# A change to a kernel

A Trainium2 kernel in raw Bass. Each change is traced through the code before it is run; then its result is given, and at the end why.

## The inputs

The reference program's inputs, by name, type and shape:

~~~text
x: float32 [100000, 96]
src: int32 [50000]
dst: int32 [50000]
edge_attr_32: float32 [50000, 32]
edge_attr_96: float32 [50000, 96]
L0_gnn_mW1: float32 [128, 96]
L0_gnn_mb1: float32 [96]
L0_gnn_mW2: float32 [96, 96]
L0_gnn_mb2: float32 [96]
L0_gnn_gW1: float32 [128, 96]
L0_gnn_gb1: float32 [96]
L0_gnn_gW2: float32 [96, 1]
L0_gnn_gb2: float32 [1]
L0_gnn_uW1: float32 [192, 96]
L0_gnn_ub1: float32 [96]
L0_gnn_uW2: float32 [96, 96]
L0_gnn_ub2: float32 [96]
L0_gnn_ln_g: float32 [96]
L0_gnn_ln_b: float32 [96]
L1_gnn_Wm1: float32 [192, 96]
L1_gnn_bm1: float32 [96]
L1_gnn_Wm2: float32 [96, 96]
L1_gnn_bm2: float32 [96]
L1_gnn_Wu1: float32 [192, 96]
L1_gnn_bu1: float32 [96]
L1_gnn_Wu2: float32 [96, 96]
L1_gnn_bu2: float32 [96]
L2_gnn_W: float32 [96, 96]
L2_gnn_b: float32 [96]
L3_gnn_W0: float32 [96, 96]
L3_gnn_b0: float32 [96]
L3_gnn_W1: float32 [96, 96]
L3_gnn_b1: float32 [96]
L3_gnn_W2: float32 [96, 96]
L3_gnn_b2: float32 [96]
~~~

## The kernel

This version passes the check below. Parts that the changes do not touch are left out, as marked.

~~~python
from contextlib import ExitStack
import concourse.bass as bass
from concourse import mybir
F32 = mybir.dt.float32
F16 = mybir.dt.float16
I32 = mybir.dt.int32
ALU = mybir.AluOpType
ACT = mybir.ActivationFunctionType
P = 128
D = 96
DA = 32
N = 100000
E = 50000
G = 4
GE = G * P
EG = 98
ET = EG * G
E_PAD = EG * GE
NG = (N + GE - 1) // GE
UNROLL = 6
GI = 2
HI, LO = 98, 1024
# ... lines 23 to 25 left out
GUESS = float(0x5F1FFFF9)
NEWTON = 2.38924456
SCALE = 0.703952253
CUBE = (-3 / 8 * SCALE ** 5, 10 / 8 * SCALE ** 3, -15 / 8 * SCALE)
ROOT = 12
# ... lines 31 to 33 left out
    def __init__(self, sem, base=0):
        self.sem, self.base = sem, base
def need(eng, count, value):
    sem, base = (count.sem, count.base) if isinstance(count, Count) else (count, 0)
    if not isinstance(value, int) or value > 0:
        eng.wait_ge(sem, value + base)
class Group:
    def __init__(self, turn, c):
        self.turn, self.c = turn, c
        self.j = c if turn is None else turn * UNROLL + c
    def shift(self, by):
        return Group(self.turn, self.c + by)
    def at(self, slots):
        return self.c % slots
# ... lines 48 to 57 left out
def pipelined(eng, n, stages):
    most = max(stage[1] for stage in stages)
    last = max([n + most] + [stage[2] for stage in stages if len(stage) > 2])
    first = (most + 2 * UNROLL - 1) // UNROLL * UNROLL
    turns = (n - 1 - first) // UNROLL
    def step(g):
        for stage, lag, *always in stages:
            if g.turn is not None or (always and g.c < always[0]) or (not always and 0 <= g.c - lag < n):
                stage(g.shift(-lag))
    for i in range(first):
        step(Group(None, i))
    with eng.Fori(0, turns) as turn:
        for c in range(UNROLL):
            step(Group(turn, first + c))
    for i in range(first + turns * UNROLL, last):
        step(Group(None, i))
def build(nc, a, out):
    with ExitStack() as ctx:
        def sb(name, shape, dt=F32):
            return ctx.enter_context(nc.sbuf_tensor(name, shape, dt))
        def sem(name):
            return ctx.enter_context(nc.semaphore(name))
        def dram(name, shape, dt=F32):
# ... lines 81 to 84 left out
        t1 = dram("t1", (E_PAD + N, D))
        t2 = dram("t2", (E_PAD + N + E_PAD, D))
# ... lines 87 to 89 left out
        before = sb("before", [HI, HI])
# ... lines 91 to 100 left out
        wm1 = sb("wm1", [D, 2, D])
# ... lines 102 to 106 left out
        bias = sb("bias", [D, 5])
        rows = sb("rows", [P, 5, D])
# ... lines 109 to 122 left out
        row_dst = sb("row_dst", [P, ET])
        row_src3 = sb("row_src3", [P, ET])
        row_srcc = sb("row_srcc", [P, ET])
# ... lines 126 to 132 stand in the diff
        home = sb("home", [HI, LO])
        has = sb("has", [HI, LO])
        off = sb("off", [HI, 1])
        info = sb("info", [HI, LO, 2])
        idx = sb("idx", [P, 6, 2, G], I32)
        idx_out = sb("idx_out", [P, 3, G], I32)
# ... lines 139 to 144 stand in the diff
        mv = sb("mv", [P, 3, 3, G, 2])
        var = sb("var", [P, 3 * G])
# ... lines 147 to 152 left out
        rstd = sb("rstd", [P, 3, 3, G])
        nmr = sb("nmr", [P, 3, 3, G])
# ... lines 155 to 161 stand in the diff
        v1 = g1
        gate = sb("gate", [P, 2, 2, G])
# ... lines 164 to 168 left out
        dst_row = sb("dst_row", [P, 3, GE + 1], I32)
        drop = sb("drop", [P, 3, G, D])
# ... lines 171 to 176 stand in the diff
        blk = xn[0:LB, 0:4, :, :].rearrange("p s c d -> p (s c d)").rearrange("p (k b e) -> p k b e", k=3, b=4)
        xo = sb("xo", [P, 3, G, D])
        oo = sb("oo", [P, 3, G, D])
        bank = [ctx.enter_context(nc.psum_tensor(f"bank{i}", [P, 512], F32)) for i in range(8)]
# ... lines 181 to 194 left out
        table_step = sem("table_step")
# ... lines 196 to 199 left out
        nd_made = sem("nd_made")
        ns_made = sem("ns_made")
        dve_turn = sem("dve_turn")
# ... lines 203 to 205 left out
        def Phase(tag, n, counts, slots, own=(), after=None):
            made = {}
            for name in counts:
                made[name] = Count(sem(f"{tag}_{name}")) if after is None else \
                    Count(after[name].sem, after[name].base + after["n"] * after["counts"][name])
            for name, (many, dmas) in slots.items():
                made[name] = []
                for s in range(many):
                    if after is None:
                        made[name].append(Count(sem(f"{tag}_{name}{s}")))
                        continue
                    extra = 16 if name == "attr" and s == (EG - 1) % many else 0
                    last = after[name][s]
                    base = last.base + ended(after["n"], many, s, after["slots"][name][1]) + extra
                    made[name].append(Count(last.sem, base))
# ... lines 221 to 228 stand in the diff
                   dict(xs=(6, G), xd=(6, G), attr=(3, 1), dst=(3, 1), x_out=(3, 1)), ["root0"])
        e1 = Phase("edge", EG, dict(e0["counts"], msg=1, upd=1, xb=0), e0["slots"], ["root1"], after=e0)
        e0["root"], e1["root"] = e0["root0"], e1["root1"]
# ... lines 232 to 253 left out
        def _(sp):
# ... lines 255 to 287 left out
            for k, name in enumerate(("L0_gnn_ln_g", "L0_gnn_ln_b", "L3_gnn_b0", "L3_gnn_b1", "L3_gnn_b2")):
                load(rows[:, k, :], a[name].partition_broadcast(P))
            sp.wait_ge(weights_in, 16 * n_weights[0])
# ... lines 291 to 307 stand in the diff
                sp.sem_inc(sp_turn, 1)
                sp.dma_start(node_view(t1, node_start(g.j) + E_PAD), xn[:, g.at(6), :, :])\
                    .then_inc(dn["x1_out"][g.at(6)].sem, 16)
            def dense_store_x2(g):
                need(sp, dn["fin"], g.j + 1)
                sp.sem_inc(sp_turn, 1)
# ... lines 314 to 317 left out
                    need(sp, dn["o_out"][before.at(3)], landed(before, 3))
                sp.sem_inc(sp_turn, 1)
# ... lines 320 to 326 stand in the diff
                def edge_load(g):
                    s = g.at(3)
                    if ph is e0:
                        need(sp, ph["tr"], g.j - 2)
                        sp.sem_inc(sp_turn, 1)
                    else:
                        need(sp, ph["msg"], g.j - 2)
                        sp.sem_inc(sp_turn, 1)
                    need(sp, ph["same"], 2 * (g.j - 2))
                    sp.sem_inc(sp_turn, 1)
                    first = g.j * GE
                    if is_last_group(g, EG):
                        full = (E - first) // P
                        rest = E - first - full * P
                        sp.dma_start(into[:, s, 0:full, :], attr[first:first + full * P, :]
                                     .rearrange("(c p) d -> p c d", p=P)).then_inc(ph["attr"][s].sem, 16)
                        sp.dma_start(into[0:rest, s, full, :], attr[E - rest:E, :]).then_inc(ph["attr"][s].sem, 16)
                    else:
                        sp.dma_start(into[:, s, :, :], edge_view(attr, first)).then_inc(ph["attr"][s].sem, 16)
                    sp.dma_start(dst_row[:, s, :], dstp[bass.ds(first, GE + 1)].partition_broadcast(P))\
                        .then_inc(ph["dst"][s].sem, 16)
                def edge_store(g):
                    need(sp, ph["upd"], last * (g.j + 1))
                    sp.sem_inc(sp_turn, 1)
# ... lines 351 to 357 stand in the diff
                    source = e1 if k == 0 else conv[0]
                    for s in range(3):
                        need(sp, source["x_out"][s], ended(EG, 3, s))
                if k == 0:
                    need(sp, e1["upd"], EG)
                def conv_load(g):
                    need(sp, ph["same"], 2 * (g.j - 2))
                    if k in (0, 3):
                        sp.sem_inc(sp_turn, 1)
                        need(sp, ph["upd"], 2 * (g.j - 5))
                    sp.sem_inc(sp_turn, 1)
                    sp.dma_start(dst_row[:, g.at(3), :], dstp[bass.ds(g.j * GE, GE + 1)].partition_broadcast(P))\
                        .then_inc(ph["dst"][g.at(3)].sem, 16)
                    if k in (0, 3):
                        first = g.j * GE + (E_PAD + N if k == 3 else 0)
                        sp.dma_start(xd[:, g.at(6), :, :], edge_view(t2, first)).then_inc(ph["res"][g.at(6)].sem, 16)
                def conv_store(g):
                    need(sp, ph["upd"], 2 * (g.j + 1))
                    sp.sem_inc(sp_turn, 1)
# ... lines 377 to 388 left out
        def _(pool):
# ... lines 390 to 394 left out
            nc.gpsimd.affine_select(out=before[:], in_=before[:], compare_op=ALU.is_ge, fill=1.0, base=0,
                                    pattern=[[-1, HI]], channel_multiplier=1).then_inc(consts, 1)
            nc.gpsimd.iota(iota_lo_i[:], pattern=[[1, LO]], base=0, channel_multiplier=0).then_inc(consts, 1)
            nc.gpsimd.iota(iota_hi_i[:], pattern=[[1, P]], base=0, channel_multiplier=0).then_inc(consts, 1)
            nc.gpsimd.iota(home_i[:], pattern=[[1, LO]], base=E_PAD, channel_multiplier=LO).then_inc(consts, 1)
            def gather(into, table, indices, done):
# ... lines 401 to 412 stand in the diff
            def info_gather(g):
                need(pool, dn["kept"], g.j - 2)
                need(pool, dn["idx"], g.j + 1)
                pool.sem_inc(pool_turn, 1)
                for which in range(2):
                    for c in range(GI):
                        gather(got[:, g.at(3), which, c, :], info_d[:, :], idx[:, g.at(6), which, c:c + 1],
                               dn["got"][g.at(3)])
            def wide(row):
# ... lines 422 to 428 stand in the diff
            def dense_oo(g):
                need(pool, dn["fin"], g.j + 1)
                need(pool, dn["o_out"][g.at(3)], freed(g, 3))
# ... lines 432 to 438 stand in the diff
                        need(pool, dn["x1_out"][s], ended(NG, 6, s))
# ... lines 440 to 446 stand in the diff
                def edge_gather(g):
                    need(pool, ph["norm"], g.j - 5)
# ... lines 449 to 453 left out
                    pool.sem_inc(pool_turn, 1)
# ... lines 455 to 458 left out
                def edge_xb(g):
                    need(pool, ph["xd"][g.at(6)], landed(g, 6, G))
                    need(pool, ph["upd"], 5 * (g.j - 5))
# ... lines 462 to 468 stand in the diff
                    if k == 0:
                        need(pool, dn["x2_out"][s], ended(NG, 3, s))
# ... lines 471 to 478 left out
                def conv_gather(g):
                    need(pool, ph["h"], g.j - 5)
                    need(pool, ph["idx"], g.j + 1)
                    pool.sem_inc(pool_turn, 1)
                    for c in range(G):
                        gather(xs[:, g.at(6), c, :], t[:, :], idx[:, g.at(6), 0, c:c + 1], ph["xs"][g.at(6)])
                def scatter(g):
                    need(pool, ph["upd"], 2 * (g.j + 1))
                    pool.sem_inc(pool_turn, 1)
# ... lines 488 to 492 left out
                def conv_root(g):
# ... lines 494 to 498 left out
                    pool.sem_inc(pool_turn, 1)
                    nc.gpsimd.tensor_tensor(rstd[:, g.at(3), 0, :], mve[:, g.at(3), :],
# ... lines 501 to 509 stand in the diff
            def normed(into, x, b, q):
                for c in range(G):
                    ins = nc.scalar.activation(into[:, c, :], x[:, c, :], ACT.Relu, bias=nmr[:, b, q, c:c + 1],
                                               scale=rstd[:, b, q, c:c + 1])
# ... lines 514 to 525 stand in the diff
                nc.scalar.activation(hdT[:, g.at(2), :], bank[0][0:D, :], ACT.Copy).then_inc(dn["r1"].sem, 1)
            def gelu1(g):
                need(act, dn["z1"], g.j + 1)
                need(act, dn["u1"], g.j - 1)
                nc.scalar.activation(u1[0:D, g.at(2), :], bank[1][0:D, :], ACT.Gelu, bias=bias[:, 2:3])\
                    .then_inc(dn["g1"].sem, 1)
            def evac2(g):
                need(act, dn["t2"], g.j + 1)
                need(act, dn["z2"], g.j - 1)
                nc.scalar.activation(hsT[0:D, g.at(2), :], bank[3][0:D, :], ACT.Copy).then_inc(dn["r2"].sem, 1)
            def relu2(g):
                need(act, dn["z2"], g.j + 1)
                need(act, dn["u2"], g.j - 1)
# ... lines 539 to 545 stand in the diff
                    b = g.shift(2).at(3)
                    need(act, ph["root"], ROOT * (g.j + 2 + 1))
# ... lines 548 to 551 left out
                    normed(hd[:, g.at(6), :, :], xd[:, g.at(6), :, :], b, 1).then_inc(ph["norm"].sem, 1)
                def evac(g):
# ... lines 554 to 561 stand in the diff
                    if first:
                        nc.scalar.activation(m1[0:D, g.at(2), :], bank[2][0:D, :], ACT.Gelu, bias=bias[:, 0:1])
# ... lines 564 to 568 left out
                def message(g):
# ... lines 570 to 578 left out
                    for c in range(G):
                        ins = nc.scalar.activation(msg[:, g.at(2), c, 0:D], mg[:, c, 0:D], ACT.Copy,
                                                   scale=gate[:, g.at(2), 1, c:c + 1])
                    ins.then_inc(ph["msg"].sem, 1)
                def update_act(g):
                    need(act, ph["z"], g.j + 1)
# ... lines 585 to 591 stand in the diff
                    need(act, ph["seg"], g.j - 1)
                    if k == 0:
                        need(act, ph["nmr"], g.j + 1)
                        normed(msg[:, g.at(2), :, 0:D], xs[:, g.at(6), :, :], b, 0).then_inc(ph["h"].sem, 1)
# ... lines 596 to 600 left out
                    for c in range(G):
                        if k == 1:
                            ins = nc.scalar.activation(msg[:, g.at(2), c, 0:D], xs[:, g.at(6), c, :], ACT.Relu,
                                                       bias=scaled[:, b, 1, c:c + 1], scale=scaled[:, b, 0, c:c + 1])
                        else:
                            ins = nc.scalar.activation(msg[:, g.at(2), c, 0:D], xs[:, g.at(6), c, :], ACT.Relu,
                                                       scale=now[:, g.at(6), 0, c:c + 1])
# ... lines 608 to 612 left out
        def _(pe):
# ... lines 614 to 622 left out
            def count(g):
# ... lines 624 to 632 left out
            pe.wait_ge(table_step, 2)
            nc.tensor.matmul(bank[5][0:HI, 0:1], before[:], cum[:, LO - 1:LO], start=True, stop=True)\
                .then_inc(offs, 1)
            def products(into, w, x, done):
                nc.tensor.matmul(into, w, x, start=True, stop=True).then_inc(done.sem, 1)
            def tr1(g):
# ... lines 639 to 642 left out
                ins.then_inc(dn["t1"].sem, 1)
            def z1(g):
                need(pe, dn["r1"], g.j + 1)
                need(pe, dn["g1"], g.j)
# ... lines 647 to 653 stand in the diff
                ins.then_inc(dn["u1"].sem, 1)
            def tr2(g):
# ... lines 656 to 659 left out
                ins.then_inc(dn["t2"].sem, 1)
            def z2(g):
# ... lines 662 to 664 left out
            def out2(g):
# ... lines 666 to 669 left out
                                           wu2[:], start=True, stop=True)
                ins.then_inc(dn["u2"].sem, 1)
# ... lines 672 to 678 stand in the diff
                def tr(g):
                    w = P if first else D
# ... lines 681 to 688 left out
                    ins.then_inc(ph["tr"].sem, 1)
                def hid(g):
                    need(pe, ph["trr"], g.j + 1)
                    need(pe, ph["act"], g.j)
                    if first:
                        nc.tensor.matmul(bank[2][0:D, :], mw1[:], hsT[:, g.at(2), :], start=True, stop=True)
# ... lines 695 to 701 stand in the diff
                    need(pe, ph["msg"], 3 * g.j if first else g.j)
                    mg = tok(bank[4], D + 1)
# ... lines 704 to 710 left out
                def seg(g):
# ... lines 712 to 717 left out
                    ins.then_inc(ph["seg"].sem, 1)
                def upd_z(g):
# ... lines 720 to 726 stand in the diff
                    need(pe, ph["g"], g.j + 1)
                    need(pe, ph["upd"], 5 * (g.j - 1) + 1 if first else g.j)
                    for c in range(G):
                        ins = nc.tensor.matmul(tok(bank[7])[:, c, :], u1[:, g.at(2), c * P:(c + 1) * P],
# ... lines 731 to 737 stand in the diff
            for k, ph in enumerate(conv):
                m = D + 1 if k == 0 else D
                def seg(g):
# ... lines 741 to 746 left out
                    ins.then_inc(ph["seg"].sem, 1)
# ... lines 748 to 757 left out
        def _(dve):
# ... lines 759 to 802 left out
            def one_hot(g):
                need(dve, counted, g.j - 1)
                dve.sem_inc(dve_turn, 1)
# ... lines 806 to 811 left out
            dve.wait_ge(counted, ET)
# ... lines 813 to 816 left out
            nc.vector.memset(has[:], 1.0).then_inc(table_step, 1)
            dve.wait_ge(table_step, 1)
            nc.vector.tensor_tensor_scan(cum[:], has[:], degi[:], 0.0, ALU.mult, ALU.add).then_inc(table_step, 1)
            dve.wait_ge(offs, 1)
            nc.vector.tensor_copy(off[:], bank[5][0:HI, 0:1])
            nc.vector.tensor_scalar(has[:], degi[:], 0.0, None, ALU.is_gt).then_inc(table_step, 1)
            dve.wait_ge(table_step, 3)
            nc.vector.tensor_scalar(cum[:], cum[:], off[:, 0:1], -1.0, ALU.add, ALU.add).then_inc(table_step, 1)
            dve.wait_ge(table_step, 4)
            nc.vector.tensor_tensor(cum[:], cum[:], home[:], ALU.subtract).then_inc(table_step, 1)
            dve.wait_ge(table_step, 5)
# ... lines 828 to 833 stand in the diff
                for c in range(G):
                    ins = nc.vector.bn_stats(stats[:, q, c, :], x[:, c, :])
                ins.then_inc(step.sem, 1)
                need(dve, step, at + 1)
                dve.sem_inc(dve_turn, 1)
                for c in range(G):
                    ins = nc.vector.bn_aggr(into[:, c, :], stats[:, q, c, :])
                ins.then_inc(step.sem, 1)
                need(dve, step, at + 2)
                dve.sem_inc(dve_turn, 1)
            def roots_of(ph, readers):
                def roots(g):
# ... lines 846 to 849 left out
                    v.tensor_scalar(var[:], mv[:, b, :, :, 1].rearrange("p q c -> p (q c)"), EPS, None, ALU.add)\
                        .then_inc(ph["root"].sem, 1)
                    need(dve, ph["root"], at + 1)
                    v.tensor_single_scalar(half[:], var[:].bitcast(I32), 1, ALU.arith_shift_right)\
                        .then_inc(ph["root"].sem, 1)
                    need(dve, ph["root"], at + 2)
                    v.tensor_scalar(guess[:].bitcast(I32), half[:], -1.0, GUESS, ALU.mult, ALU.add)\
                        .then_inc(ph["root"].sem, 1)
                    need(dve, ph["root"], at + 3)
                    v.tensor_tensor(sq[:, 0, :], guess[:], guess[:], ALU.mult).then_inc(ph["root"].sem, 1)
                    need(dve, ph["root"], at + 4)
                    v.tensor_tensor(res[:, 0, :], sq[:, 0, :], var[:], ALU.mult).then_inc(ph["root"].sem, 1)
                    need(dve, ph["root"], at + 5)
                    v.scalar_tensor_tensor(out=root1[:], in0=res[:, 0, :], scalar=-NEWTON, in1=guess[:],
                                           op0=ALU.add, op1=ALU.mult).then_inc(ph["root"].sem, 1)
                    need(dve, ph["root"], at + 6)
                    v.tensor_tensor(sq[:, 1, :], root1[:], root1[:], ALU.mult).then_inc(ph["root"].sem, 1)
                    need(dve, ph["root"], at + 7)
                    v.tensor_tensor(res[:, 1, :], sq[:, 1, :], var[:], ALU.mult).then_inc(ph["root"].sem, 1)
                    need(dve, ph["root"], at + 8)
                    v.tensor_scalar(sq[:, 0, :], res[:, 1, :], CUBE[0], CUBE[1], ALU.mult, ALU.add)\
                        .then_inc(ph["root"].sem, 1)
                    need(dve, ph["root"], at + 9)
                    v.tensor_tensor(sq[:, 1, :], sq[:, 0, :], res[:, 1, :], ALU.mult).then_inc(ph["root"].sem, 1)
                    need(dve, ph["root"], at + 10)
                    r = rstd[:, b, :, :].rearrange("p q c -> p (q c)")
                    v.scalar_tensor_tensor(out=r, in0=sq[:, 1, :], scalar=CUBE[2], in1=root1[:],
                                           op0=ALU.add, op1=ALU.mult).then_inc(ph["root"].sem, 1)
                    need(dve, ph["root"], at + 11)
                    v.scalar_tensor_tensor(out=nmr[:, b, :, :].rearrange("p q c -> p (q c)"),
                                           in0=mv[:, b, :, :, 0].rearrange("p q c -> p (q c)"), scalar=-1.0, in1=r,
                                           op0=ALU.mult, op1=ALU.mult).then_inc(ph["root"].sem, 1)
                return roots
            def wide(row):
                return row.unsqueeze(1).broadcast_to([P, G, D])
            def dense_moments(g):
# ... lines 886 to 896 stand in the diff
                dve.sem_inc(dve_turn, 1)
                for c in range(G):
                    ins = nc.vector.scalar_tensor_tensor(out=yg[:, g.at(2), c, :], in0=y[:, g.at(2), c, :],
                                                         scalar=mv[:, b, q, c, 0:1], in1=rows[:, 0, :],
                                                         op0=ALU.subtract, op1=ALU.mult)
                ins.then_inc(ph["upd"].sem, 1)
                need(dve, ph["upd"], per * g.j + 4)
                for c in range(G):
                    ins = nc.vector.scalar_tensor_tensor(out=into[:, c, :], in0=yg[:, g.at(2), c, :],
                                                         scalar=rstd[:, b, q, c:c + 1], in1=shifted[:, c, :],
                                                         op0=ALU.mult, op1=ALU.add)
                ins.then_inc(ph["upd"].sem, 1)
# ... lines 909 to 923 stand in the diff
                need(dve, dn["oo"], g.j - 2)
                dve.sem_inc(dve_turn, 1)
                nc.vector.tensor_tensor(xo[:, g.at(3), :, :], xn[:, g.at(6), :, :], tok(bank[5 + 2 * g.at(2)]), ALU.add)\
                    .then_inc(dn["fin"].sem, 1)
            def info_idx(g):
                need(dve, dn["got"][g.at(3)], freed(g, 3, 2 * GI))
                dve.sem_inc(dve_turn, 1)
                nc.vector.tensor_copy(idx[:, g.at(6), 0, 0:GI], src_at[:, bass.ds(g.j * GI, GI)])
                nc.vector.tensor_copy(idx[:, g.at(6), 1, 0:GI], dst_at[:, bass.ds(g.j * GI, GI)])\
                    .then_inc(dn["idx"].sem, 1)
            def info_keep(g):
                need(dve, dn["got"][g.at(3)], landed(g, 3, 2 * GI))
                dve.sem_inc(dve_turn, 1)
                nc.vector.tensor_copy(row_src[:, bass.ds(g.j * GI, GI)], got[:, g.at(3), 0, :, 0])
                nc.vector.tensor_copy(ns[:, bass.ds(g.j * GI, GI)], got[:, g.at(3), 0, :, 1])
# ... lines 939 to 948 stand in the diff
            need(dve, dn["oo"], NG)
            need(dve, dn["kept"], NG)
# ... lines 951 to 955 left out
            nc.vector.tensor_tensor(row_src3[:], row_src[:], in_tab[:], ALU.add).then_inc(idx_step, 1)
            dve.wait_ge(idx_step, 3)
            def match_of(ph):
                def match(g):
                    s = g.at(3)
                    need(dve, ph["dst"][s], landed(g, 3))
                    need(dve, ph["seg"], g.j - 2)
                    need(dve, ph["agg"], G * (g.j - 2))
                    dve.sem_inc(dve_turn, 1)
                    here = dst_row[:, s, 1:1 + GE].rearrange("p (c e) -> p c e", e=P)
                    nc.vector.tensor_tensor(
                        same[:, s, :, :], here,
                        cols[:, 1, bass.ds(g.j * G, G)].unsqueeze(2).broadcast_to([P, G, P]),
                        ALU.is_equal).then_inc(ph["same"].sem, 1)
                    nc.vector.tensor_tensor(
                        goes_on[:, s, :, :], here,
                        dst_row[:, s, 0:GE].rearrange("p (c e) -> p c e", e=P)[:, :, 0:1].broadcast_to([P, G, P]),
                        ALU.is_equal).then_inc(ph["same"].sem, 1)
                return match
            def sums_of(ph, b, m, done):
                def sums(g):
# ... lines 977 to 990 left out
            for ph in (e0, e1):
                first = ph is e0
                def take_idx(g):
# ... lines 994 to 998 left out
                    nc.vector.tensor_copy(idx[:, s, 1, :], (dst_at if first else row_dst)[:, bass.ds(g.j * G, G)])\
                        .then_inc(ph["idx"].sem, 1)
                def edge_moments(g):
# ... lines 1002 to 1004 left out
                    dve.sem_inc(dve_turn, 1)
# ... lines 1006 to 1008 left out
                    ins.then_inc(ph["mom"].sem, 1)
                    need(dve, ph["mom"], 2 * g.j + 1)
                    dve.sem_inc(dve_turn, 1)
# ... lines 1012 to 1014 left out
                    ins.then_inc(ph["mom"].sem, 1)
                    need(dve, ph["mom"], 2 * g.j + 2)
                def times_drop(g):
# ... lines 1018 to 1020 left out
                    nc.vector.tensor_tensor(msg[:, g.at(2), :, 0:D], tok(bank[4], D + 1)[:, :, 0:D],
                                            drop[:, g.at(3), :, :], ALU.mult).then_inc(ph["msg"].sem, 1)
# ... lines 1023 to 1034 stand in the diff
                        .then_inc(ph["upd"].sem, 1)
                def read_rows(g):
                    return ((ph["norm"], g.j - 4 if g.turn is not None else min(g.j - 4, EG)),)
                if not first:
                    for s in range(3):
                        need(dve, e0["x_out"][s], ended(EG, 3, s))
# ... lines 1041 to 1049 stand in the diff
                pipelined(dve, EG, stages)
                need(dve, ph["z"], EG)
                need(dve, ph["norm"], EG)
            for k, ph in enumerate(conv):
# ... lines 1054 to 1058 left out
                nc.vector.memset(aggT[:, 2, GE - 1:GE], 0.0).then_inc(idx_step, 1)
                dve.wait_ge(idx_step, 5 + k)
                def take_idx(g):
# ... lines 1062 to 1065 left out
                    dve.sem_inc(dve_turn, 1)
# ... lines 1067 to 1069 left out
                    nc.vector.tensor_copy(idx[:, s, 0, :], where[:, bass.ds(g.j * G, G)]).then_inc(ph["idx"].sem, 1)
# ... lines 1071 to 1085 left out
                        .then_inc(ph["nmr"].sem, 1)
# ... lines 1087 to 1105 left out
                        nc.vector.tensor_copy(deg[:, bass.ds(g.j * G, G)], u[:, :, D]).then_inc(ph["upd"].sem, 1)
# ... lines 1107 to 1111 left out
                        ins.then_inc(ph["upd"].sem, 1)
# ... lines 1113 to 1119 left out
                        ins.then_inc(ph["upd"].sem, 2)
                        return
                    ins.then_inc(ph["upd"].sem, 1)
# ... lines 1123 to 1126 left out
                        .then_inc(ph["upd"].sem, 1)
                sums = sums_of(ph, lambda g: bank[g.at(2)], m, ph["u"])
                if k >= 2:
                    stages = [(match_of(ph), 2), (sums, 3), (finish, 4)]
                else:
                    stages = [(minus_mean, 3)] + ([(times_ns, 3)] if k == 1 else []) + \
                        [(row_moments, 2), (match_of(ph), 2), (sums, 4), (finish, 5)]
# ... lines 1134 to 1140 stand in the diff
        'L1_gnn_Wm1', 'L1_gnn_bm1', 'L1_gnn_Wm2', 'L1_gnn_bm2', 'L1_gnn_Wu1', 'L1_gnn_bu1', 'L1_gnn_Wu2',
        'L1_gnn_bu2', 'L2_gnn_W', 'L2_gnn_b', 'L3_gnn_W0', 'L3_gnn_b0', 'L3_gnn_W1', 'L3_gnn_b1',
# ... lines 1143 to 1159 left out
~~~

## The check

Each version is built for the chip and then run in the instruction-level simulator with its race detector on. The run must end, and the outputs must be finite and agree with the reference within bounds. A version can fail by a data race, a semaphore race, a deadlock, NaN or inf, wrong values, a read of memory that it has not written, or a refusal by the build. The simulator fills memory that was never written with NaN and refuses most reads of bytes that still belong to an earlier tile.

## Change 1, to the kernel above

~~~diff
--- before.py
+++ after.py
@@ -126,7 +126,6 @@
         ns = sb("ns", [P, ET])
         nd = sb("nd", [P, ET])
         hot_hi = sb("hot_hi", [P, 2, 2, P], F16)
-        hot_lo = sb("hot_lo", [P, 2, 2, LO], F16)
         degi = sb("degi", [HI, LO])
         deg = sb("deg", [P, ET])
         cum = sb("cum", [HI, LO])
@@ -139,6 +138,8 @@
         got = sb("got", [P, 3, 2, GI, 2])
         xs = sb("xs", [P, 6, G, D])
         xd = sb("xd", [P, 6, G, D])
+        hot_lo = xd[:].rearrange("p s c d -> p (s c d)")[:, 0:2 * LO].bitcast(F16)\
+            .rearrange("p (s w n) -> p s w n", s=2, w=2)
         hs = sb("hs", [P, 3, G, P])
         hd = sb("hd", [P, 6, G, D])
         stats = sb("stats", [P, 3, G, 6])
@@ -155,7 +156,7 @@
         scaled = sb("scaled", [P, 3, 2, G])
         neg_half = sb("neg_half", [P, 1])
         hsT = sb("hsT", [P, 2, GE])
-        hdT = sb("hdT", [D, 3, GE])
+        hdT = sb("hdT", [D, 6, GE])
         m1 = sb("m1", [D + 1, 2, GE])
         g1 = sb("g1", [D + 1, 2, GE])
         u1 = sb("u1", [D + 1, 2, GE])
@@ -171,6 +172,7 @@
         aggT = sb("aggT", [D + 1, 3, GE])
         y = sb("y", [P, 2, G, D])
         yg = sb("yg", [P, 2, G, D])
+        yx = sb("yx", [P, G, D])
         xb = sb("xb", [P, 3, G, D])
         dego = xb[0:HI, :, :, :].rearrange("p s c d -> p (s c d)")[:, 0:LO]
         xn = sb("xn", [P, 6, G, D])
@@ -221,8 +223,8 @@
             for name in own:
                 made[name] = Count(sem(f"{tag}_{name}"))
             return dict(made, n=n, counts=counts, slots=slots)
-        dn = Phase("dense", NG, dict(norm=1, mom=2, t1=1, r1=1, z1=1, g1=1, u1=1, upd=7, t2=1, r2=1, z2=1, g2=1,
-                                     u2=1, fin=1, norm2=1, xb=1, oo=1, idx=1, kept=1),
+        dn = Phase("dense", NG, dict(norm=1, mom=2, t1=1, r1=1, z1=1, g1=1, u1=1, upd=4, yu=3, t2=1, r2=1, z2=1, g2=1,
+                                     u2=1, fin=1, norm2=1, norm_y=1, xb=1, oo=1, idx=1, kept=1),
                    dict(x_in=(6, 1), x1_out=(6, 1), x2_out=(3, 1), o_out=(3, 1), got=(3, 2 * GI)), ["root"])
         e0 = Phase("edge", EG, dict(idx=1, mom=2, norm=1, same=2, tr=1, trr=1, hid=1, act=1, tok=1, msg=3, seg=1,
                                     agg=G, z=1, g=1, u=1, upd=5, xb=1),
@@ -291,17 +293,17 @@
             for c, k in ((c1, 2), (c2, 3)):
                 sp.dma_start(c[E_PAD:E_PAD + 1, :], rows[0:1, k, :]).then_inc(rows_ready, 16)
             sp.wait_ge(table_step, 7)
-            sp.wait_ge(ns_made, 1)
+            sp.wait_ge(ns_made, 10)
             sp.dma_start(info_d.rearrange("(h l) c -> h (l c)", l=LO), info[:].rearrange("h l c -> h (l c)"))\
                 .then_inc(info_out, 16)
             def dense_load(g):
-                need(sp, dn["upd"], 7 * (g.j - 5))
+                need(sp, dn["upd"], 4 * (g.j - 5))
                 sp.sem_inc(sp_turn, 1)
                 need(sp, dn["xb"], g.j - 5)
                 sp.sem_inc(sp_turn, 1)
                 sp.dma_start(xd[:, g.at(6), :, :], node_view(a["x"], node_start(g.j))).then_inc(dn["x_in"][g.at(6)].sem, 16)
             def dense_store_x1(g):
-                need(sp, dn["upd"], 7 * (g.j + 1))
+                need(sp, dn["upd"], 4 * (g.j + 1))
                 if is_last_group(g, NG):
                     before = g.shift(-1)
                     need(sp, dn["x1_out"][before.at(6)], landed(before, 6))
@@ -320,7 +322,7 @@
                 sp.dma_start(node_view(t2, node_start(g.j) + E_PAD), xo[:, g.at(3), :, :])\
                     .then_inc(dn["x2_out"][g.at(3)].sem, 16)
                 sp.dma_start(node_view(out, node_start(g.j)), oo[:, g.at(3), :, :]).then_inc(dn["o_out"][g.at(3)].sem, 16)
-            pipelined(sp, NG, [(dense_load, 0), (dense_store_x1, 5), (dense_store_x2, 8)])
+            pipelined(sp, NG, [(dense_load, 0), (dense_store_x1, 6), (dense_store_x2, 9)])
             def edge_phase(ph, t, last, behind):
                 attr = a["edge_attr_32"] if ph is e0 else a["edge_attr_96"]
                 into = hs[:, :, :, D:D + DA] if ph is e0 else drop[:, :, :, :]
@@ -351,7 +353,7 @@
                     sp.dma_start(edge_view(t, g.j * GE), xo[:, g.at(3), :, :]).then_inc(ph["x_out"][g.at(3)].sem, 16)
                 pipelined(sp, EG, [(edge_load, 1), (edge_store, behind)])
             need(sp, dn["t2"], NG)
-            edge_phase(e0, t1, 5, 8)
+            edge_phase(e0, t1, 5, 9)
             edge_phase(e1, t2, 1, 7)
             for k, ph in enumerate(conv):
                 if k in (0, 3):
@@ -401,12 +403,7 @@
                 nc.gpsimd.indirect_dma_start(
                     out=into, out_offset=None, in_=table,
                     in_offset=bass.IndirectOffsetOnAxis(ap=indices, axis=0)).then_inc(done.sem, 16)
-            def root(into, of, done):
-                nc.gpsimd.tensor_tensor(into, of, neg_half[0:of.shape[0], 0:1].broadcast_to(list(of.shape)), ALU.pow)\
-                    .then_inc(done, 1)
-            pool.wait_ge(table_step, 1)
             pool.wait_ge(const_step, 1)
-            root(info[:, :, 1], dego, ns_made)
             pool.wait_ge(info_out, 16)
             pool.wait_ge(weights_in, 16 * n_weights[0])
             pool.wait_ge(idx_step, 1)
@@ -422,7 +419,7 @@
                 return row.unsqueeze(1).broadcast_to([P, G, D])
             def dense_xb(g):
                 need(pool, dn["x_in"][g.at(6)], landed(g, 6))
-                need(pool, dn["upd"], 7 * (g.j - 2))
+                need(pool, dn["upd"], 4 * (g.j - 2))
                 pool.sem_inc(pool_turn, 1)
                 nc.gpsimd.tensor_tensor(xb[:, g.at(3), :, :], xd[:, g.at(6), :, :], wide(rows[:, 1, :]), ALU.add)\
                     .then_inc(dn["xb"].sem, 1)
@@ -432,7 +429,7 @@
                 pool.sem_inc(pool_turn, 1)
                 nc.gpsimd.tensor_tensor(oo[:, g.at(3), :, :], xo[:, g.at(3), :, :], wide(relu_b2[:]), ALU.add)\
                     .then_inc(dn["oo"].sem, 1)
-            pipelined(pool, NG, [(dense_xb, 1), (info_gather, 0), (dense_oo, 6)])
+            pipelined(pool, NG, [(dense_xb, 1), (info_gather, 0), (dense_oo, 7)])
             for ph, t in ((e0, a["x"]), (e1, t1)):
                 if ph is e1:
                     for s in range(6):
@@ -440,7 +437,7 @@
                     for s in range(3):
                         need(pool, e0["x_out"][s], ended(EG, 3, s))
                 else:
-                    need(pool, dn["upd"], 7 * NG)
+                    need(pool, dn["upd"], 4 * NG)
                     need(pool, dn["fin"], NG)
                     for s in range(6):
                         need(pool, dn["x1_out"][s], ended(NG, 6, s))
@@ -462,7 +459,7 @@
                     pool.sem_inc(pool_turn, 1)
                     nc.gpsimd.tensor_tensor(xn[:, g.at(6), :, :], xd[:, g.at(6), :, :], wide(rows[:, 1, :]), ALU.add)\
                         .then_inc(ph["xb"].sem, 1)
-                pipelined(pool, EG, [(edge_gather, 0)] + ([(edge_xb, 2)] if ph is e0 else []))
+                pipelined(pool, EG, [(edge_gather, 0)] + ([(edge_xb, 3)] if ph is e0 else []))
             for k, ph in enumerate(conv):
                 before_ph = e1 if k == 0 else conv[k - 1]
                 for s in range(3):
@@ -501,9 +498,6 @@
                                             neg_half[:, 0:1].broadcast_to([P, G]), ALU.pow).then_inc(ph["std"].sem, 1)
                 pipelined(pool, EG, [(conv_gather, 0)] + ([(conv_root, 2)] if k < 2 else []) +
                           ([(scatter, 5)] if k == 3 else []))
-                if k == 0:
-                    need(pool, ph["upd"], 2 * EG)
-                    root(nd[:], deg[:], nd_made)
         @block.scalar
         def _(act):
             act.wait_ge(weights_in, 16 * n_weights[0])
@@ -514,12 +508,20 @@
                 return ins
             def norm1(g):
                 need(act, dn["root"], ROOT * (g.j + 1))
-                need(act, dn["upd"], 7 * (g.j - 3) + 1)
+                need(act, dn["yu"], 3 * (g.j - 3) + 1)
                 normed(hd[:, g.at(3), :, :], xd[:, g.at(6), :, :], g.at(3), 0).then_inc(dn["norm"].sem, 1)
             def norm2(g):
-                need(act, dn["root"], ROOT * (g.j + 3 + 1))
+                need(act, dn["root"], ROOT * (g.j + 4 + 1))
                 need(act, dn["t2"], g.j - 2)
-                normed(hs[:, g.at(3), :, 0:D], xn[:, g.at(6), :, :], g.shift(3).at(3), 2).then_inc(dn["norm2"].sem, 1)
+                normed(hs[:, g.at(3), :, 0:D], xn[:, g.at(6), :, :], g.shift(4).at(3), 2).then_inc(dn["norm2"].sem, 1)
+            def norm_y(g):
+                b = g.shift(2).at(3)
+                need(act, dn["root"], ROOT * (g.j + 2 + 1))
+                need(act, dn["upd"], 4 * (g.j - 2) + 1)
+                for c in range(G):
+                    ins = nc.scalar.activation(yg[:, g.at(2), c, :], y[:, g.at(2), c, :], ACT.Identity,
+                                               bias=nmr[:, b, 1, c:c + 1], scale=rstd[:, b, 1, c:c + 1])
+                ins.then_inc(dn["norm_y"].sem, 1)
             def evac1(g):
                 need(act, dn["t1"], g.j + 1)
                 need(act, dn["z1"], g.j - 1)
@@ -539,7 +541,7 @@
                 nc.scalar.activation(v1[0:D, g.at(2), :], bank[4][0:D, :], ACT.Relu, bias=bias[:, 4:5])\
                     .then_inc(dn["g2"].sem, 1)
             act.wait_ge(const_step, 1)
-            pipelined(act, NG, [(gelu1, 1), (relu2, 4), (norm1, 0), (norm2, 3), (evac1, 0), (evac2, 3)])
+            pipelined(act, NG, [(gelu1, 1), (relu2, 5), (norm1, 0), (norm2, 4), (evac1, 0), (norm_y, 2), (evac2, 4)])
             for ph in (e0, e1):
                 first = ph is e0
                 def norms(g):
@@ -554,8 +556,8 @@
                     need(act, ph["tr"], g.j + 1)
                     need(act, ph["hid"], g.j - 1)
                     nc.scalar.activation(hsT[0:P if first else D, g.at(2), :], bank[0][0:P if first else D, :], ACT.Copy)
-                    need(act, ph["z"], g.j - 2)
-                    nc.scalar.activation(hdT[:, g.at(3), :], bank[1][0:D, :], ACT.Copy).then_inc(ph["trr"].sem, 1)
+                    need(act, ph["z"], g.j - 5)
+                    nc.scalar.activation(hdT[:, g.at(6), :], bank[1][0:D, :], ACT.Copy).then_inc(ph["trr"].sem, 1)
                 def hidden(g):
                     need(act, ph["hid"], g.j + 1)
                     need(act, ph["tok"], g.j - 1)
@@ -585,7 +587,10 @@
                     need(act, ph["u"], g.j - 1)
                     nc.scalar.activation(u1[0:D, g.at(2), :], bank[6][0:D, :], ACT.Gelu if first else ACT.Relu,
                                          bias=bias[:, 2:3] if first else bias[:, 4:5]).then_inc(ph["g"].sem, 1)
-                pipelined(act, EG, [(norms, 2)] + ([(message, 3)] if first else []) + [(evac, 2), (update_act, 5), (hidden, 2)])
+                if first:
+                    pipelined(act, EG, [(norms, 2), (message, 4), (update_act, 6), (hidden, 3), (evac, 2)])
+                else:
+                    pipelined(act, EG, [(norms, 2), (evac, 2), (update_act, 5), (hidden, 2)])
             for k, ph in enumerate(conv):
                 def rows_in(g):
                     b = g.at(3)
@@ -647,7 +652,7 @@
                 products(bank[1][0:D, :], uw1[:, 0, :], hdT[:, g.at(2), :], dn["z1"])
             def out1(g):
                 need(pe, dn["g1"], g.j + 1)
-                need(pe, dn["upd"], 7 * (g.j - 2) + 1)
+                need(pe, dn["yu"], 3 * (g.j - 2) + 1)
                 for c in range(G):
                     ins = nc.tensor.matmul(tok(bank[2 + 4 * g.at(2)])[:, c, :], u1[:, g.at(2), c * P:(c + 1) * P],
                                            uw2[:], start=True, stop=True)
@@ -672,7 +677,7 @@
             pe.wait_ge(col_step, 3)
             pe.wait_ge(table_step, 7)
             pe.wait_ge(const_step, 1)
-            pipelined(pe, NG, [(z1, 1), (z2, 4), (out1, 1), (out2, 4), (tr1, 0), (tr2, 3)])
+            pipelined(pe, NG, [(z1, 1), (z2, 5), (out1, 1), (out2, 5), (tr1, 0), (tr2, 4)])
             need(pe, dn["fin"], NG)
             for ph in (e0, e1):
                 first = ph is e0
@@ -695,7 +700,7 @@
                         products(bank[3][0:D, :], gw1[:], hsT[:, g.at(2), :], ph["hid"])
                     else:
                         nc.tensor.matmul(bank[2][0:D, :], wm1[:, 0, :], hsT[0:D, g.at(2), :], start=True, stop=False)
-                        nc.tensor.matmul(bank[2][0:D, :], wm1[:, 1, :], hdT[:, g.at(3), :], start=False, stop=True)\
+                        nc.tensor.matmul(bank[2][0:D, :], wm1[:, 1, :], hdT[:, g.at(6), :], start=False, stop=True)\
                             .then_inc(ph["hid"].sem, 1)
                 def tokens(g):
                     need(pe, ph["act"], g.j + 1)
@@ -720,7 +725,7 @@
                     w = uw1 if first else wu1
                     need(pe, ph["agg"], G * (g.j + 1))
                     need(pe, ph["g"], g.j)
-                    nc.tensor.matmul(bank[6][0:D, :], w[:, 0, :], hdT[:, g.at(3), :], start=True, stop=False)
+                    nc.tensor.matmul(bank[6][0:D, :], w[:, 0, :], hdT[:, g.at(6), :], start=True, stop=False)
                     nc.tensor.matmul(bank[6][0:D, :], w[:, 1, :], aggT[0:D, g.at(3), :], start=False, stop=True)\
                         .then_inc(ph["z"].sem, 1)
                 def upd_u(g):
@@ -731,7 +736,7 @@
                                                (uw2 if first else wu2)[:], start=True, stop=True)
                     ins.then_inc(ph["u"].sem, 1)
                 if first:
-                    pipelined(pe, EG, [(seg, 4), (tokens, 3), (tr, 2), (upd_u, 6), (upd_z, 5), (hid, 2)])
+                    pipelined(pe, EG, [(seg, 5), (tokens, 4), (upd_u, 7), (upd_z, 6), (hid, 3), (tr, 2)])
                 else:
                     pipelined(pe, EG, [(seg, 4), (tokens, 3), (tr, 2), (upd_z, 5), (hid, 2), (upd_u, 5)])
                 need(pe, ph["upd"], (5 if first else 1) * EG)
@@ -828,6 +833,25 @@
             nc.vector.tensor_tensor(cum[:], cum[:], has[:], ALU.mult).then_inc(table_step, 1)
             dve.wait_ge(table_step, 6)
             nc.vector.tensor_tensor(info[:, :, 0], cum[:], home[:], ALU.add).then_inc(table_step, 1)
+            def degree_roots(into, of, scratch, done):
+                p, q, r, t = scratch
+                v = nc.vector
+                def then(ins, step):
+                    ins.then_inc(done, 1)
+                    dve.wait_ge(done, step)
+                then(v.tensor_single_scalar(p.bitcast(I32), of.bitcast(I32), 1, ALU.arith_shift_right), 1)
+                then(v.tensor_scalar(q.bitcast(I32), p.bitcast(I32), -1.0, GUESS, ALU.mult, ALU.add), 2)
+                then(v.tensor_tensor(p, q, q, ALU.mult), 3)
+                then(v.tensor_tensor(r, p, of, ALU.mult), 4)
+                then(v.scalar_tensor_tensor(out=t, in0=r, scalar=-NEWTON, in1=q, op0=ALU.add, op1=ALU.mult), 5)
+                then(v.tensor_tensor(p, t, t, ALU.mult), 6)
+                then(v.tensor_tensor(r, p, of, ALU.mult), 7)
+                then(v.tensor_scalar(p, r, CUBE[0], CUBE[1], ALU.mult, ALU.add), 8)
+                then(v.tensor_tensor(q, p, r, ALU.mult), 9)
+                then(v.scalar_tensor_tensor(out=into, in0=q, scalar=CUBE[2], in1=t, op0=ALU.add, op1=ALU.mult), 10)
+            x_flat = [b[:, :, :, :].rearrange("p s c d -> p (s c d)") for b in (xs, xd, hd)]
+            degree_roots(info[:, :, 1], dego,
+                         [b[0:HI, i * LO:(i + 1) * LO] for b in x_flat[0:2] for i in range(2)], ns_made)
             dve.wait_ge(weights_in, 16 * n_weights[0])
             nc.vector.tensor_scalar(relu_b2[:], rows[:, 4, :], 0.0, None, ALU.max).then_inc(idx_step, 1)
             def moments(x, into, q, step, at):
@@ -886,11 +910,11 @@
                 need(dve, dn["x_in"][g.at(6)], landed(g, 6))
                 dve.sem_inc(dve_turn, 1)
                 moments(xd[:, g.at(6), :, :], mv[:, g.at(3), 0, :, :], 0, dn["mom"], 2 * g.j)
-            def update_y(ph, g, hd_slot, u_bank, per, b, q):
+            def update_y(step, g, hd_slot, u_bank, per, b, q):
                 nc.vector.tensor_tensor(y[:, g.at(2), :, :], hd[:, hd_slot, :, :], tok(u_bank), ALU.add)\
-                    .then_inc(ph["upd"].sem, 1)
-                need(dve, ph["upd"], per * g.j + 1)
-                moments(y[:, g.at(2), :, :], mv[:, b, q, :, :], q, ph["upd"], per * g.j + 1)
+                    .then_inc(step.sem, 1)
+                need(dve, step, per * g.j + 1)
+                moments(y[:, g.at(2), :, :], mv[:, b, q, :, :], q, step, per * g.j + 1)
             def update_x(ph, g, lag, per, q, into, shifted):
                 b = g.shift(lag).at(3)
                 need(dve, ph["root"], ROOT * (g.j + lag + 1))
@@ -909,15 +933,23 @@
             def dense_y(g):
                 need(dve, dn["u1"], g.j + 1)
                 dve.sem_inc(dve_turn, 1)
-                update_y(dn, g, g.at(3), bank[2 + 4 * g.at(2)], 7, g.shift(2).at(3), 1)
+                need(dve, dn["norm_y"], g.j - 1)
+                dve.sem_inc(dve_turn, 1)
+                update_y(dn["yu"], g, g.at(3), bank[2 + 4 * g.at(2)], 3, g.shift(2).at(3), 1)
             def dense_x(g):
                 need(dve, dn["xb"], g.j + 1)
                 need(dve, dn["x1_out"][g.at(6)], freed(g, 6))
                 need(dve, dn["fin"], g.j - 5)
                 dve.sem_inc(dve_turn, 1)
-                update_x(dn, g, 2, 7, 1, xn[:, g.at(6), :, :], xb[:, g.at(3), :, :])
-                need(dve, dn["upd"], 7 * g.j + 5)
-                moments(xn[:, g.at(6), :, :], mv[:, g.shift(3).at(3), 2, :, :], 2, dn["upd"], 7 * g.j + 5)
+                need(dve, dn["norm_y"], g.j + 1)
+                dve.sem_inc(dve_turn, 1)
+                nc.vector.tensor_tensor(yx[:], yg[:, g.at(2), :, :], wide(rows[:, 0, :]), ALU.mult)\
+                    .then_inc(dn["upd"].sem, 1)
+                need(dve, dn["upd"], 4 * g.j + 1)
+                nc.vector.tensor_tensor(xn[:, g.at(6), :, :], yx[:], xb[:, g.at(3), :, :], ALU.add)\
+                    .then_inc(dn["upd"].sem, 1)
+                need(dve, dn["upd"], 4 * g.j + 2)
+                moments(xn[:, g.at(6), :, :], mv[:, g.shift(4).at(3), 2, :, :], 2, dn["upd"], 4 * g.j + 2)
             def dense_finish(g):
                 need(dve, dn["u2"], g.j + 1)
                 need(dve, dn["x2_out"][g.at(3)], freed(g, 3))
@@ -939,10 +971,11 @@
                 nc.vector.tensor_copy(row_dst[:, bass.ds(g.j * GI, GI)], got[:, g.at(3), 1, :, 0])\
                     .then_inc(dn["kept"].sem, 1)
             def read_dense(g):
-                return ((dn["norm"], g.j - 2), (dn["norm2"], g.j - 5))
+                done = ((dn["norm"], g.j - 2), (dn["norm_y"], g.j - 4), (dn["norm2"], g.j - 6))
+                return done if g.turn is not None else [(count, min(value, NG)) for count, value in done]
             dve.wait_ge(info_out, 16)
-            pipelined(dve, NG, [(info_idx, 0), (dense_moments, 0), (dense_y, 2), (roots_of(dn, read_dense), 0, NG + 3),
-                                (dense_x, 2), (info_keep, 2), (dense_finish, 5)])
+            pipelined(dve, NG, [(info_idx, 0), (dense_moments, 0), (dense_y, 2), (roots_of(dn, read_dense), 0, NG + 4),
+                                (dense_x, 3), (info_keep, 2), (dense_finish, 6)])
             need(dve, dn["fin"], NG)
             for s in range(3):
                 need(dve, dn["x2_out"][s], ended(NG, 3, s))
@@ -1023,12 +1056,12 @@
                 def new_y(g):
                     need(dve, ph["u"], g.j + 1)
                     dve.sem_inc(dve_turn, 1)
-                    update_y(ph, g, g.at(6), bank[7], 5, g.shift(7).at(3), 2)
+                    update_y(ph["upd"], g, g.at(6), bank[7], 5, g.shift(8).at(3), 2)
                 def new_x(g):
                     need(dve, ph["x_out"][g.at(3)], freed(g, 3))
                     if first:
                         need(dve, ph["xb"], g.j + 1)
-                        update_x(ph, g, 7, 5, 2, xo[:, g.at(3), :, :], xn[:, g.at(6), :, :])
+                        update_x(ph, g, 8, 5, 2, xo[:, g.at(3), :, :], xn[:, g.at(6), :, :])
                         return
                     need(dve, ph["u"], g.j + 1)
                     nc.vector.tensor_tensor(xo[:, g.at(3), :, :], xd[:, g.at(6), :, :], tok(bank[7]), ALU.add)\
@@ -1041,9 +1074,9 @@
                     nc.vector.memset(aggT[:, 2, GE - 1:GE], 0.0).then_inc(idx_step, 1)
                     dve.wait_ge(idx_step, 4)
                 sums = sums_of(ph, lambda g: bank[5], D, ph["z"])
-                roots = (roots_of(ph, read_rows), 0, EG + (7 if first else 2))
+                roots = (roots_of(ph, read_rows), 0, EG + (8 if first else 2))
                 if first:
-                    stages = [(take_idx, 0), (edge_moments, 2), (match_of(ph), 2), (new_y, 7), roots, (sums, 4), (new_x, 7)]
+                    stages = [(take_idx, 0), (edge_moments, 2), (match_of(ph), 3), (new_y, 8), roots, (sums, 5), (new_x, 8)]
                 else:
                     stages = [(take_idx, 0), (edge_moments, 2), roots, (match_of(ph), 2), (new_x, 6),
                               (times_drop, 3), (sums, 4)]
@@ -1134,7 +1167,7 @@
                 pipelined(dve, EG, [(take_idx, 0)] + stages)
                 if k == 0:
                     need(dve, ph["upd"], 2 * EG)
-                    dve.wait_ge(nd_made, 1)
+                    degree_roots(nd[:], deg[:], [x_flat[2][:, i * ET:(i + 1) * ET] for i in range(4)], nd_made)
 _INS = ['x', 'src', 'dst', 'edge_attr_32', 'edge_attr_96',
         'L0_gnn_mW1', 'L0_gnn_mb1', 'L0_gnn_mW2', 'L0_gnn_mb2', 'L0_gnn_gW1', 'L0_gnn_gb1', 'L0_gnn_gW2',
         'L0_gnn_gb2', 'L0_gnn_uW1', 'L0_gnn_ub1', 'L0_gnn_uW2', 'L0_gnn_ub2', 'L0_gnn_ln_g', 'L0_gnn_ln_b',
~~~

### Trace

1. The diff, in order.
- `hot_lo` leaves its own tensor and becomes an F16 view of `xd`.
- `hdT` goes from 3 slots to 6; new `yx` [P, G, D].
- `dn`: `upd` 7→4, new counts `yu=3`, `norm_y=1`.
- sp: `ns_made` wait 10, `upd` multiples 4, lags 6/9, `edge_phase(e0, ..., 9)`.
- pool: `root` and its waits removed; `upd` multiples 4, `dense_oo` lag 7, `edge_xb` lag 3.
- act: `norm1` waits on `yu`, `norm2` shift 4, new `norm_y`, evac ring 6, new e0 lags.
- pe: `out1` waits on `yu`, new lags, `hdT` at(6).
- dve: `degree_roots`, `dense_y`, `dense_x`, `read_dense`, lag 8 in e0, `nd` computed on VectorE.

2. Space. `hot_lo` frees 2·2·1024·2 = 8192 B. `hdT` adds 3·512·4 = 6144 B and `yx` 4·96·4 = 1536 B. Net −512 B.

3. `hot_lo` over `xd`. `xd` holds 6·4·96 = 2304 words; the view takes 2048 words = 4096 F16 = 2·2·1024. Can a load land on it while PE counts? VectorE passes `dve.wait_ge(counted, ET)` before the table work, and sp issues `dense_load` only after `ns_made` 10, which follows it. Ordered.

4. `degree_roots` for `info[:, :, 1]`. Scratch p, q are `xs` words 0:1024 and 1024:2048, r, t the same of `xd`. The formula matches `roots_of`: square, times x, (−NEWTON)·q, square, times x, cube, product, final. Each of ten steps increments and waits, so each RAW is closed as the Trainium skill's VectorE page demands. `info[:, :, 0]` is the interleaved half; sp waits for `table_step` 7 and `ns_made` 10. Pool overwrites `xb` (`dego`) after `info_out` 16, which comes later still. Would a zero degree break it? q≈1.15e19, t≈−2.7e19, t·t overflows, then inf·0. Any clamp of `dego` is in left-out lines; the old pow gave inf there as well, so the printed lines do not show a finite input turned bad.

5. `nd`. `x_flat[2]` is `hd`, 2304 words; 4·392 = 1568. It runs after `upd` 2·EG of conv 0, with edge readers of `hd` long done. A row counts at least its own edge. The final wait is `nd_made` 10 inside the helper, and the removed wait for 1 is covered.

6. Dense counts. `dense_y`: y gives 3j+1, bn_stats 3j+2, bn_aggr 3j+3. `dense_x`: product 4j+1, sum 4j+2, moments start at 4j+2 and end at 4j+4. These equal the constants 3 and 4. All printed `dn["upd"]` waits use 4.

7. `mv` slots. At step s: group s moments in s%3; `dense_y`(s−2) writes (s−2+2)%3 = s%3 before roots(s). `dense_x`(s−3) writes (s−3+4)%3 = (s+1)%3 after roots(s), hence for roots(s+1). `norm2`(j) waits ROOT·(j+5), roots step j+4, slot (j+4)%3. Last: j=195 needs 12·200; roots run while c < 200. Agreed. Step 3 reads slot 0, q=2 before any `dense_x` value: group 0 writes slot 1 only in step 3. Slot 0, q=2 was read at step 0 before any `dense_x` value already, so this adds no new address.

8. Overwriting `rstd`/`nmr` at roots(g): users of step g−3 are norm1(g−3), norm_y(g−5), norm2(g−7). Required counts g−2, g−4, g−6 are exactly `read_dense`. In the tail g=199 asks for norm 197, clamped to 196.

9. `norm_y`. It reads y after ROOT·(j+3), which follows y(j) on VectorE. It writes yg[j%2] after `upd` ≥ 4(j−2)+1, the product of j−2. `dense_y`(j) waits `norm_y` ≥ j−1, so y[j%2] of j−2 has been read. Algebra: (y·rstd − mean·rstd)·gain + xb equals the old result. The bias is a [P,1] scalar and ScalarE takes it. `yx` is VectorE-only and its reader waits.

10. Dense deadlock. VectorE step s: `dense_x`(s−3) needs norm_y(s−3), ScalarE step s−1. That step needs roots(s−1), evac1(s−1) (PE tr1(s−1)), and `upd` 4(s−5)+1, group s−5 of VectorE step s−2. PE tr1(s−1) follows out2(s−6), which needs relu2(s−6), earlier in ScalarE step s−1. `dense_finish`(s−6) needs oo(s−9), pool step s−2, and x2_out(s−9), sp step s, whose prerequisite is `upd` of s−6, VectorE step s−3. dense_y(s−2) needs u1(s−2), PE step s−1. Everything points backwards. hd (3 slots): norm1(j) waits y(j−3). Bank 2/6: out1(j) waits y(j−2).

11. e0, ring of `hdT`. evac(j) writes j%6 after z ≥ j−5, so upd_z(j−6) is complete; that ran in PE step j. upd_z(j) reads at PE step j+6, while evac(j+6) is ScalarE step j+8. In e1 hid reads at(6) too. At e1's start, evac(0) has no z wait, but tr(0) of e1 is issued after PE waits for all e0 updates.

12. e0, `hd` has 6 slots and new_y is lag 8. norms(s−2) at ScalarE step s overwrites group s−8, read by new_y(s−8) at VectorE step s. norms waits ROOT·(s+1), i.e. roots(s), and `new_y` stands before `roots` in the stage list. Closed by that order.

13. e0, cycle. PE step s: seg(s−5), tokens(s−4), upd_u(s−7), upd_z(s−6), hid(s−3), tr(s−2). upd_u needs `upd` 5(s−8)+1, from VectorE step s, whose new_y(s−8) needs u(s−8), PE step s−1. match(s−3) needs seg(s−6), PE s−1, and dst loaded in sp step s−2. tokens needs hidden(s−4), ScalarE s−1. update_act(s−6) needs z(s−6), which PE issues ahead of tr(s−2), the only one needing norms(s−2), first in ScalarE step s. evac(s−2) needs hid(s−4). sums(s−5) needs seg(s−5), PE's first. No ring.

14. e0, other slots. same/goes_on: match(j) waits seg(j−3) and agg 4(j−2). xn: edge_xb(j) waits `upd` 5(j−5), group j−6. edge_xb(s−3) is three pool steps before gather(s+3) reuses its xd slot; the gather's full wait is in left-out lines, so that close is partial. roots run to c < 106 and new_x(97) needs 12·106. The store at lag 9 needs new_x(s−9), VectorE step s−1.

15. Forecast. No fault follows from the printed lines. The riskiest new access is ScalarE's read of `y` and write of `yg` in `norm_y`, closed by `need(dve, dn["norm_y"], g.j - 1)` and `need(act, dn["upd"], 4 * (g.j - 2) + 1)`. What stays uncertain is the size-changing bitcast and the unseen lines on `dego`. A pass is expected.

Verdict before the run: it passes the check (chance of passing: 80 in 100).

### Result

The version passed the check.

## Why change 1 passed

A near version deadlocked:

~~~text
DeadlockException: Deadlock detected!
simulate(): machine quiescent with 9 timeline(s) still parked — deadlock:
  Core 0: DVE waits for an instruction of its own.
  The program has branches, so an instruction said to be still to come may never run.
  Core 0: DVE is stuck at I-13485 (BNStats, kernel.py:859): dense_upd (Sem129) is 4 and must be >= 8. DVE I-13488 (BNStats, kernel.py:859) would add 1, but comes 3 instructions after this wait, on the same engine; 149 more instructions would add to it.
[cut]
~~~

From that version to this one (the hunks that bear on the fault; 8 others are left out):

~~~diff
--- before.py
+++ after.py
@@ -224,5 +224,5 @@
                 made[name] = Count(sem(f"{tag}_{name}"))
             return dict(made, n=n, counts=counts, slots=slots)
-        dn = Phase("dense", NG, dict(norm=1, mom=2, t1=1, r1=1, z1=1, g1=1, u1=1, upd=7, t2=1, r2=1, z2=1, g2=1,
+        dn = Phase("dense", NG, dict(norm=1, mom=2, t1=1, r1=1, z1=1, g1=1, u1=1, upd=4, yu=3, t2=1, r2=1, z2=1, g2=1,
                                      u2=1, fin=1, norm2=1, norm_y=1, xb=1, oo=1, idx=1, kept=1),
                    dict(x_in=(6, 1), x1_out=(6, 1), x2_out=(3, 1), o_out=(3, 1), got=(3, 2 * GI)), ["root"])
@@ -911,9 +911,9 @@
                 dve.sem_inc(dve_turn, 1)
                 moments(xd[:, g.at(6), :, :], mv[:, g.at(3), 0, :, :], 0, dn["mom"], 2 * g.j)
-            def update_y(ph, g, hd_slot, u_bank, per, b, q):
+            def update_y(step, g, hd_slot, u_bank, per, b, q):
                 nc.vector.tensor_tensor(y[:, g.at(2), :, :], hd[:, hd_slot, :, :], tok(u_bank), ALU.add)\
-                    .then_inc(ph["upd"].sem, 1)
-                need(dve, ph["upd"], per * g.j + 1)
-                moments(y[:, g.at(2), :, :], mv[:, b, q, :, :], q, ph["upd"], per * g.j + 1)
+                    .then_inc(step.sem, 1)
+                need(dve, step, per * g.j + 1)
+                moments(y[:, g.at(2), :, :], mv[:, b, q, :, :], q, step, per * g.j + 1)
             def update_x(ph, g, lag, per, q, into, shifted):
                 b = g.shift(lag).at(3)
@@ -936,5 +936,5 @@
                 need(dve, dn["norm_y"], g.j - 1)
                 dve.sem_inc(dve_turn, 1)
-                update_y(dn, g, g.at(3), bank[2 + 4 * g.at(2)], 7, g.shift(2).at(3), 1)
+                update_y(dn["yu"], g, g.at(3), bank[2 + 4 * g.at(2)], 3, g.shift(2).at(3), 1)
             def dense_x(g):
                 need(dve, dn["xb"], g.j + 1)
@@ -946,9 +946,9 @@
                 nc.vector.tensor_tensor(yx[:], yg[:, g.at(2), :, :], wide(rows[:, 0, :]), ALU.mult)\
                     .then_inc(dn["upd"].sem, 1)
-                need(dve, dn["upd"], 7 * g.j + 4)
+                need(dve, dn["upd"], 4 * g.j + 1)
                 nc.vector.tensor_tensor(xn[:, g.at(6), :, :], yx[:], xb[:, g.at(3), :, :], ALU.add)\
                     .then_inc(dn["upd"].sem, 1)
-                need(dve, dn["upd"], 7 * g.j + 5)
-                moments(xn[:, g.at(6), :, :], mv[:, g.shift(4).at(3), 2, :, :], 2, dn["upd"], 7 * g.j + 5)
+                need(dve, dn["upd"], 4 * g.j + 2)
+                moments(xn[:, g.at(6), :, :], mv[:, g.shift(4).at(3), 2, :, :], 2, dn["upd"], 4 * g.j + 2)
             def dense_finish(g):
                 need(dve, dn["u2"], g.j + 1)
~~~

The easiest break is the counter behind `dense_y`. The change puts `dense_y` at lag 2 and `dense_x` at lag 3, so VectorE issues, in step 3, `dense_y` of group 1, then the roots, then `dense_x` of group 0. One counter with seven increments per group fits only if both stages of a group run before the next group's `dense_y`, as they did when both had lag 2.

The near version kept that counter. Group 0's y sum and moments give 3, and group 1's y sum gives 4. The next wait is 7·1+1 = 8. The missing four increments of group 0 belong to `dense_x`, behind that wait on the same in-order queue. The message agrees: DVE stuck at a BNStats, `dense_upd` 4, needed 8.

The passing version declares `upd=4, yu=3` and calls `update_y(dn["yu"], g, g.at(3), bank[2 + 4 * g.at(2)], 3, ...)`. Group 1 now waits for `yu` 3·1+1 = 4, which its own sum supplies. `dense_x` waits for 4j+1 and 4j+2 on `upd`, which only `dense_x` raises. In e0 one counter of 5 still fits, because `new_y` and `new_x` both have lag 8.

The rule comes from the code and the message: a wait on an engine's own count must be met by increments issued earlier.

On a chip. No chip run of this version is shown, and a pass in the simulator leaves that open.

The trace in hindsight. The forecast was right. Step 6 bears on it: 3j+1 to 3j+3 stand on `yu` and 4j+1 to 4j+4 on `upd`, two counters, each raised by one stage. Step 7 set out the order of the VectorE stages, but neither step said that this order rules out one shared counter; step 10 looked for a ring between engines instead. 

The pass settles for the simulator the doubts about the size-changing bitcast, a zero in `dego`, and the gather's wait in step 14. Step 5's "A row counts at least its own edge", step 4's clamp, step 7's early read of `mv`, and step 13's waits of `tr` and `seg` rested on left-out lines or a guess.

To carry over. When two stages of one engine that raise the same semaphore are given different lags, write out the issue order over one step and check that each wait of the form per·j + k is met by increments issued before it.
